# A change to a kernel

A Trainium2 kernel in raw Bass. Each change is traced through the code before it is run; then its result is given, and at the end why.

## The inputs

From the reference program:

~~~python
kernel_name = 'mk_adaln_attn_ffn_d1_seqx_r4_9a31cd'
~~~

The reference program's inputs, by name, type and shape:

~~~text
x: float32 [4, 512, 256]
cond_256: float32 [4, 64]
L0_cond_q_right: float32 [4, 64]
L0_cond_spectral_gate: float32 [1, 1, 1, 64]
L0_attn_Wq: float32 [256, 256]
L0_attn_bq: float32 [256]
L0_attn_Wk: float32 [256, 256]
L0_attn_bk: float32 [256]
L0_attn_Wv: float32 [256, 256]
L0_attn_bv: float32 [256]
L0_cond2_Wq: float32 [256, 256]
L0_cond2_Wk: float32 [256, 256]
L0_cond2_Wv: float32 [256, 256]
L0_cond2_Wo: float32 [256, 256]
L0_cond2_g1w: float32 [256, 64]
L0_cond2_g1b: float32 [256]
L0_cond2_b1w: float32 [256, 64]
L0_cond2_b1b: float32 [256]
L0_cond2_g2w: float32 [256, 64]
L0_cond2_g2b: float32 [256]
L0_cond2_b2w: float32 [256, 64]
L0_cond2_b2b: float32 [256]
L0_cond2_gate_w: float32 [1024, 256]
L0_cond2_hid_w: float32 [1024, 256]
L0_cond2_out_w: float32 [256, 1024]
L0_ffn_weight_int8: int8 [256, 256]
L0_ffn_weight_scale: float32 [256, 1]
L0_ffn_bias: float32 [256]
~~~

## The kernel

This version passes the check below. Parts that the changes do not touch are left out, as marked.

~~~python
from contextlib import ExitStack
import numpy as np
import concourse.bass as bass
from concourse import mybir
ALU = mybir.AluOpType
ACT = mybir.ActivationFunctionType
AX = mybir.AxisListType
F32 = mybir.dt.float32
F32R = mybir.dt.float32r
BF16 = mybir.dt.bfloat16
I32 = mybir.dt.int32
I8 = mybir.dt.int8
P = 128
B, T, D = 4, 512, 256
C = D // P
NT = T // P
HEADS, DH = 16, 16
HG = 4
GROUPS = HEADS // HG
HID = 1024
NF = HID // P
QD = 64
DT = 64
EPS_Q, EPS_N, EPS_S = 1e-8, 1e-6, 1e-5
MASKED = -3e38
ROUND = 1.5 * 2.0 ** 23
RSQRT_SEED = 0x5F3759DF
PARTS = 3
ROWS = DH * 6
SHIFT = 2
M_ORDER = []
# ... lines 32 to 36 left out
NM = len(M_ORDER)
M_TURN = [M_ORDER.index(("turn", g)) for g in range(GROUPS)]
STEPS = GROUPS * NT * 2
Q_AFTER_F = 2
M_BEHIND = {4: (1, 1, 1, 1, 1, 1), 5: (1, 1, 2, 1, 1, 2), 6: (1, 1, 2, 1, 1, 2), 7: (1, 1, 1, 1, 1, 1, 1, 1, 1, 1)}
PRODUCT_AT = 3
M_AHEAD = sum(sum(v) for v in M_BEHIND.values())
DOWN_LAG = 2
WARM = (14, 2, 12, 13, 4, 5, 8, 10, 12, 12, 28)
OUT_ORDER = (3, 0, 1, 2)
OUT_TILES = [(b, m, m == 1 and b != OUT_ORDER[-1]) for b in OUT_ORDER for m in range(C)]
SPREAD_AT = 1
X3_AT = (0, 3)
TURN_O = 12
X_AT = 12
STK = 16 * 6
M_AHEAD_FIRST = 27
M_PER_STEP = [2, 1, 2, 1, 2, 1, 2, 1, 2, 2, 2, 2, 3, 2, 3, 2, 2, 2, 3, 1, 1, 2, 1, 1] + [2] * 8
M_PER_STEP_FIRST = [3, 3, 3, 3, 3, 3, 4, 3, 2, 2, 2, 2, 2, 1, 2, 1, 2, 2, 2, 3, 2, 3, 2, 2] + [2] * 8
def m_bank(p, first):
    return 4 + p % (4 if first and p < M_AHEAD_FIRST else 2)
def m_schedule(first):
    at, plan = M_AHEAD_FIRST if first else M_AHEAD, []
    for t in range(STEPS):
        n = (M_PER_STEP_FIRST if first else M_PER_STEP)[t]
        plan.append(list(range(at, min(at + n, NM))))
        at = min(at + n, NM)
    return plan
def rotation_tables():
    sl = np.array([[1, -1, -1, -1], [1, 1, -1, 1], [1, 1, 1, -1], [1, -1, 1, 1]], np.float32)
    sr = np.array([[1, -1, -1, -1], [1, 1, 1, -1], [1, -1, 1, 1], [1, 1, -1, 1]], np.float32)
    conj = np.array([1, -1, -1, -1], np.float32)
    sr = sr * np.array([[conj[k ^ j] for j in range(4)] for k in range(4)], np.float32)
    return sl, sr
def build(nc, xT, rot, cst, wa, ba, bv, wq2, wo, wg, wu, wd, gbw, gbb, condT, w8, ws8, onesr, out):
    with ExitStack() as ctx:
        def sb(name, shape, dt=F32, c=ctx):
            return c.enter_context(nc.sbuf_tensor(name, shape, dt))
        def sem(name):
            return ctx.enter_context(nc.semaphore(name))
        pairs = [ctx.enter_context(nc.psum_tensor(f"banks{2 * i}{2 * i + 1}", [P, 2, 512], F32)) for i in range(4)]
        bank = [pairs[i // 2][:, i % 2, :] for i in range(8)]
# ... lines 79 to 91 left out
        gball = sb("gball", [P, B, 8])
        gb1, gb2 = sb("gb1", [P, 4]), sb("gb2", [P, 4])
        sc8 = sb("sc8", [P, 4])
        small = sb("small", [P, 80])
        xf = sb("xf", [P, C, T])
        sqr = sb("sqr", [P, 2, T])
        xh, xl = sb("xh", [P, C, T], F32R), sb("xl", [P, C, T], F32R)
        x1b, x3b = sb("x1b", [P, C, T]), sb("x3b", [P, C, T])
        vx = sb("vx", [P, NT, HEADS, 2 * DH])
        onat, oraw = sb("onat", [P, NT, D]), sb("oraw", [P, 2, T])
# ... lines 102 to 108 left out
        def scope(*tensors):
            with ExitStack() as c:
                got = [sb(*t, c=c) for t in tensors]
            return got
        h1h, h1l, h2h, h2l, sg, hf, swh, swl = scope(
            ("h1h", [P, C, T], F32R), ("h1l", [P, C, T], F32R), ("h2h", [P, C, T], F32R), ("h2l", [P, C, T], F32R),
            ("sg", [P, 2, T], F32), ("hf", [P, 2, T], F32), ("swh", [P, 3, T], F32R), ("swl", [P, 3, T], F32R))
        SL = T + 384 + 256 + 128
# ... lines 117 to 125 left out
        ctx.enter_context(nc.sbuf_tensor("region1", [P, 36 * 256], F32))
# ... lines 127 to 130 left out
        ctx.enter_context(nc.sbuf_tensor("region2", [P, 32 * 256], F32))
        (qp,) = scope(("qp", [P, 4, 3, T], BF16))
        oh, ol = scope(("oh", [P, C, T], F32R), ("ol", [P, C, T], F32R))
        q8, yt = scope(("q8", [P, B, C, T], BF16), ("yt", [P, 2, T], F32))
        ctx.enter_context(nc.sbuf_tensor("region3", [P, 12 * 256], F32))
        x1d = nc.dram_tensor("x1d", [B, P, C, T], F32).ap()
        x3d = nc.dram_tensor("x3d", [B, P, C, T], F32).ap()
        qpd = nc.dram_tensor("qpd", [C, 2, PARTS, P, T], BF16).ap()
        rowd = nc.dram_tensor("rowd", [GROUPS, SHIFT, HG * T], BF16).ap()
# ... lines 140 to 147 left out
        x1_ps, x1_ok = sem("x1_ps"), sem("x1_ok")
        nrm = [dict((n, sem(f"{n}_{k}")) for n in ("sq_ok", "sqs_ok", "sum_ps", "chain", "bc_ps", "hf_ok", "hh_ok", "hl_ok", "gb_ok")) for k in (1, 2)]
        qkv2_ps, qa_ok, r_ok, qb_ok, qc_ok, vx_ok = (sem(n) for n in ("qkv2_ps", "qa_ok", "r_ok", "qb_ok", "qc_ok", "vx_ok"))
        qp_out, stk = [sem("q_out"), sem("k_out")], [sem(f"stk{g}") for g in range(GROUPS)]
        m_ps, m_ok, nb_ok = sem("m_ps"), sem("m_ok"), sem("nb_ok")
        row_out, row_in = sem("row_out"), [sem("row_in0"), sem("row_in1")]
        st_ps, exp_ok, pv_ps, oraw_ok, ot_ps, rzo_ok, on_ok = (sem(n) for n in ("st_ps", "exp_ok", "pv_ps", "oraw_ok", "ot_ps", "rzo_ok", "on_ok"))
        of_ps, oh_ok, ol_ok, wo_ps, x2_ok = (sem(n) for n in ("of_ps", "oh_ok", "ol_ok", "wo_ps", "x2_ok"))
        g_ps, u_ps, sg_ok, hf_ok, swh_ok, swl_ok, d_ps, x3_ok, am_ok = (sem(n) for n in ("g_ps", "u_ps", "sg_ok", "hf_ok", "swh_ok", "swl_ok", "d_ps", "x3_ok", "am_ok"))
        gmax_ok, xs_ok, ra_ok, rb_ok, q8_ok, y_ps, yt_ok, y_ok = (sem(n) for n in ("gmax_ok", "xs_ok", "ra_ok", "rb_ok", "q8_ok", "y_ps", "yt_ok", "y_ok"))
        x1c_ok, y_pool = sem("x1c_ok"), sem("y_pool")
        block = ctx.enter_context(nc.Block())
        def x1_of(b):
            return x1b[:, :, :] if b == B - 1 else xr1[:, b, :, :]
        def x3_of(b):
            return x3b[:, :, :] if b == B - 1 else xr3[:, b, :, :]
        def jcols(j):
            at = sum(T - P * i for i in range(j))
            return at, at + T - P * j
        @block.sync
        def _(sp):
# ... lines 169 to 181 left out
            def row(n, g):
                sp.wait_ge(m_ok, n * NM + M_TURN[g] + 1)
                sp.dma_start(rowd[g].rearrange("s (r l) -> r s l", l=P), nb[:, g % 2, :, :]).then_inc(row_out, 16)
                sp.wait_ge(row_out, n * 16 * GROUPS + 16 * (g + 1))
                sp.dma_start(qs[ROWS:ROWS + SHIFT, HG * g:HG * (g + 1), :],
                             rowd[g].rearrange("s (h l) -> s h l", l=T)).then_inc(row_in[g % 2], 16)
            def body(old, new):
                if new is not None:
                    sp.wait_ge(x1_ok, new * 2 + 2)
                    sp.dma_start(x1d[new], x1b[:, :, :]).then_inc(x1_out, 16)
                    for ct in range(C):
                        for op in range(2):
# ... lines 194 to 197 left out
                        def stack_rows(op, g):
                            parts = qpd[ct, op].rearrange("s (d h) t -> s d h t", d=DH)[:, :, HG * (g % 2):HG * (g % 2 + 1), :]
                            stack, heads = (qs, ks)[op], slice(HG * g, HG * (g + 1))
                            if op == 0:
                                twice = parts[0:2].rearrange("s d h t -> (s d) h t").unsqueeze(0).broadcast_to([2, 2 * DH, HG, T])
                                sp.dma_start(stack[0:4 * DH, heads, :], twice).then_inc(stk[g], 16)
                            else:
                                for i in range(2):
                                    twice = parts[1 + i:2 + i].broadcast_to([2, DH, HG, T])
                                    sp.dma_start(stack[2 * DH * i:2 * DH * (i + 1), heads, :], twice).then_inc(stk[g], 16)
                            sp.dma_start(stack[4 * DH:ROWS, heads, :], parts[0:3:2]).then_inc(stk[g], 16)
                        sp.wait_ge(qp_out[0], new * 32 + 16 * ct + 16)
                        stack_rows(0, 2 * ct)
                        sp.wait_ge(qp_out[1], new * 32 + 16 * ct + 16)
                        stack_rows(1, 2 * ct)
                        stack_rows(0, 2 * ct + 1)
                        stack_rows(1, 2 * ct + 1)
                    row(new, 0)
                if new is not None:
                    row(new, 1)
                    if old is not None:
                        sp.wait_ge(x3_ok, old * 2 + 2)
                        sp.dma_start(x3d[old], x3b[:, :, :]).then_inc(x3_out, 16)
                    sp.wait_ge(nrm[0]["hh_ok"], new * 2 + 2)
                    sp.wait_ge(nrm[0]["hl_ok"], new * 2 + 2)
                    nxt = new + 1
                    sp.dma_start(xf[:, :, :], xT[nxt].rearrange("(k p) t -> p k t", p=P)).then_inc(x_in, 16)
                    row(new, 2)
                    row(new, 3)
            body(None, 0)
            with sp.Fori(0, B - 1) as i:
                body(i, i + 1)
            sp.wait_ge(pv_ps, B * STEPS)
            for b in range(B - 1):
                sp.dma_start(xr3[:, b, :, :], x3d[b]).then_inc(re_in[b], 16)
                sp.dma_start(xr1[:, b, :, :], x1d[b]).then_inc(re_in[b], 16)
            for i, (b, m, by_pool) in enumerate(OUT_TILES):
                count = sum(1 for tile in OUT_TILES[:i + 1] if tile[2] == by_pool)
                sp.wait_ge(y_pool if by_pool else y_ok, count)
                sp.dma_start(out[b, P * m:P * (m + 1), :], x1_of(b)[:, m, :]).then_inc(y_out, 16)
            sp.wait_ge(y_out, 16 * B * C)
            sp.wait_ge(x1_out, 16 * B)
            sp.wait_ge(x3_out, 16 * (B - 1))
            sp.wait_ge(x_in, 16 * (B + 1))
        @block.tensor
        def _(pe):
            def mm(o, l, r, start, stop):
                return nc.tensor.matmul(o, l, r, start=start, stop=stop)
            def mm3(o, lh, ll, rh, rl, start, stop):
                mm(o, lh, rh, start, False)
                mm(o, lh, rl, False, False)
                return mm(o, ll, rh, False, stop)
            def norm_sum(k, n, bk):
                s = nrm[k]
                pe.wait_ge(s["sqs_ok"], n + 1)
                for tt in range(NT):
                    last = mm(bank[bk][:, tt:tt + 1], sqr[:, 0, P * tt:P * (tt + 1)], onesc[:, 0:1], True, True)
                last.then_inc(s["sum_ps"], 1)
            def norm_spread(k, n, bk):
                s = nrm[k]
                pe.wait_ge(s["chain"], n * CH + CH)
                for tt in range(NT):
                    last = mm(bank[bk][:, P * tt:P * (tt + 1)], nr[:, tt:tt + 1].broadcast_to([P, P]), ident[:, :], True, True)
                last.then_inc(s["bc_ps"], 1)
            def max_entry(n, p, first):
                bk = bank[m_bank(p, first)]
                before = [i for i in range(p) if m_bank(i, first) == m_bank(p, first)]
                if before:
                    pe.wait_ge(m_ok, n * NM + before[-1] + 1)
                else:
                    pe.wait_ge(vx_ok, n * 2 + p % 2 + 1)
                kind, u = M_ORDER[p]
                if kind == "max":
                    g, c, lt = u // (HG * NT), u % (HG * NT) // NT, u % NT
                    h = HG * g + c
                    if u % (HG * NT) == 0:
                        pe.wait_ge(stk[g], n * STK + STK)
                    mm(bk[:, :], qs[0:ROWS, h, P * lt:P * (lt + 1)], ks[0:ROWS, h, :], True, True).then_inc(m_ps, 1)
                else:
                    pe.wait_ge(m_ok, n * NM + M_ORDER.index(("max", (u + 1) * HG * NT - 1)) + 1)
                    nc.tensor.transpose(bk[0:HG * NT, 0:P], nmx[:, u % 2, :], ident[:, :]).then_inc(m_ps, 1)
            def pv(n, q, between=lambda: None):
                g, mt, pair = q // 8, q % 8 // 2, q % 2
                if q % 8 == 0 and g >= 2:
                    pe.wait_ge(on_ok, n * GROUPS + g - 1)
                for j in range(2):
                    if j == 1:
                        between()
                    c = 2 * pair + j
                    last = mm(bank[6 + g % 2][32 * c:32 * c + 32, :], vx[:, mt, HG * g + c, :], p2[:, q // 2 % 4, c, :],
                              mt == 0, mt == NT - 1)
                last.then_inc(pv_ps, 1)
            def turn_o(n, g):
                pe.wait_ge(oraw_ok, n * GROUPS + g + 1)
                for lt in range(NT):
                    last = nc.tensor.transpose(bank[6 + g % 2][:, P * lt:P * (lt + 1)], oraw[:, g % 2, P * lt:P * (lt + 1)], ident[:, :])
                last.then_inc(ot_ps, 1)
            def keep_warm(n, bk):
                for _ in range(n):
                    mm(bank[bk][:, :], idle[:, 0:P], idle[:, :], True, True)
            pe.wait_ge(idle_ok, 1)
            keep_warm(WARM[0], 0)
            pe.wait_ge(su_dve, SU_MT)
            pe.wait_ge(ld_w1, 16)
            for i, (c0, c1, ct) in enumerate(W1_PIECES):
                for kt in range(C):
                    last = mm(bank[4 + i][:, 0:c1 - c0], mt_[:, kt, P * ct:P * (ct + 1)], st1[:, kt, c0:c1],
                              kt == 0, kt == C - 1)
                last.then_inc(su_pe, 1)
            pe.wait_ge(ld_misc, 16 * 6)
            def body(old, new):
                if new is not None:
                    pe.wait_ge(xh_ok, new + 1)
                    pe.wait_ge(xl_ok, new + 1)
                    if old is None:
                        pe.wait_ge(su_dve, SU_W1_QK)
                for u in range(4):
                    if old is not None and u == 1:
                        pe.wait_ge(exp_ok, old * STEPS + STEPS)
                        pv(old, STEPS - 1)
                        if new is None:
                            keep_warm(WARM[4], 4)
                    if old is not None and u == 3:
                        turn_o(old, GROUPS - 1)
                        if new is None:
                            keep_warm(WARM[5], 4)
                    if new is not None:
                        for kt in range(C):
                            last = mm3(bank[u][:, :], w1h[:, kt, P * u:P * (u + 1)], w1l[:, kt, P * u:P * (u + 1)],
                                       xh[:, kt, :], xl[:, kt, :], kt == 0, kt == C - 1)
                        last.then_inc(qkv1_ps, 1)
                if old is not None:
                    pe.wait_ge(on_ok, old * GROUPS + GROUPS)
                    for ct in range(C):
                        for lt in range(NT):
                            last = nc.tensor.transpose(bank[6 + ct][:, P * lt:P * (lt + 1)], onat[:, lt, P * ct:P * (ct + 1)], ident[:, :])
                        last.then_inc(of_ps, 1)
                if new is not None:
                    if old is None:
                        pe.wait_ge(su_dve, SU_W1)
                    for vv in range(2):
                        for j in range(2):
                            tt = 2 * vv + j
                            for kt in range(C):
                                last = mm3(bank[4 + vv][:, D * j:D * (j + 1)], xh[:, kt, P * tt:P * (tt + 1)], xl[:, kt, P * tt:P * (tt + 1)],
                                           w1h[:, kt, 2 * D:3 * D], w1l[:, kt, 2 * D:3 * D], kt == 0, kt == C - 1)
                        last.then_inc(qkv1_ps, 1)
                if new is None:
                    keep_warm(WARM[6], 4)
                if old is not None:
                    pe.wait_ge(oh_ok, old * 2 + 2)
                    pe.wait_ge(ol_ok, old * 2 + 2)
                    for m in range(C):
                        for kt in range(C):
                            last = mm3(bank[6 + m][:, :], woh[:, kt, P * m:P * (m + 1)], wol[:, kt, P * m:P * (m + 1)],
                                       oh[:, kt, :], ol[:, kt, :], kt == 0, kt == C - 1)
                        last.then_inc(wo_ps, 1)
                if new is not None:
                    pe.wait_ge(qk1l_ok, new * 4 + 4)
                    for jt in range(NT):
                        for ct in range(C):
                            last = mm3(bank[jt][:, 0:T - P * jt], q1h[:, 2 + ct, P * jt:P * (jt + 1)], q1l[:, 2 + ct, P * jt:P * (jt + 1)],
                                       q1h[:, ct, P * jt:T], q1l[:, ct, P * jt:T], ct == 0, ct == C - 1)
                        last.then_inc(lg_ps, 1)
                if new is None:
                    keep_warm(WARM[7], 4)
                if old is not None:
                    norm_sum(1, old, 6)
                if new is None:
                    keep_warm(WARM[8], 4)
                if new is not None:
                    pe.wait_ge(vt_ok, new * 2 + 2)
                    for m in range(C):
                        for kt in range(C):
                            mm3(bank[4 + m][:, :], mih[:, kt, P * m:P * (m + 1)], mil[:, kt, P * m:P * (m + 1)],
                                xh[:, kt, :], xl[:, kt, :], kt == 0, False)
                    pe.wait_ge(v1h_ok, new * 2 + 2)
                    pe.wait_ge(v1l_ok, new * 2 + 2)
                    for jt in range(NT):
                        if old is not None and jt == SPREAD_AT:
                            norm_spread(1, old, 6)
                        pe.wait_ge(ph_ok, new * NT + jt + 1)
                        pe.wait_ge(pl_ok, new * NT + jt + 1)
                        a, b = jcols(jt)
                        for m in range(C):
                            last = mm3(bank[4 + m][:, P * jt:T], v1h[:, jt, P * m:P * (m + 1)], v1l[:, jt, P * m:P * (m + 1)],
                                       ph[:, a:b], pl[:, a:b], False, jt == NT - 1)
                            if jt == NT - 1:
                                last.then_inc(x1_ps, 1)
                else:
                    norm_spread(1, old, 6)
                    keep_warm(WARM[9], 4)
                def down(f, slot, half=range(C)):
                    pe.wait_ge(swh_ok, old * NF + f + 1)
                    pe.wait_ge(swl_ok, old * NF + f + 1)
                    for m in half:
                        last = mm3(bank[6 + m][:, :], wdh[:, f, P * m:P * (m + 1)], wdl[:, f, P * m:P * (m + 1)],
                                   swh[:, f % 3, :], swl[:, f % 3, :], f == 0, f == NF - 1)
                        if m == C - 1:
                            last.then_inc(d_ps, 1)
                        m_behind(min(f + DOWN_LAG, NF - 1), slot + m)
                if old is not None:
                    if new is None or not isinstance(old, int):
                        pe.wait_ge(su_pool, SU_POOL)
                ahead = iter(range(M_AHEAD))
                def m_behind(f, slot):
                    if new is not None and old is not None and f in M_BEHIND and slot < len(M_BEHIND[f]):
                        for _ in range(M_BEHIND[f][slot]):
                            max_entry(new, next(ahead), False)
                def qk2(u):
                    op, ct = u % 2, u // 2
                    if u >= 2:
                        pe.wait_ge(r_ok, new * 4 + u - 1)
                    c0 = D * op + P * ct
                    for kt in range(C):
                        if u == 0:
                            pe.wait_ge(nrm[0]["hh_ok"], new * 2 + kt + 1)
                            pe.wait_ge(nrm[0]["hl_ok"], new * 2 + kt + 1)
                        last = mm3(bank[4 + u % 2][:, :], w2h[:, kt, c0:c0 + P], w2l[:, kt, c0:c0 + P],
                                   h1h[:, kt, :], h1l[:, kt, :], kt == 0, kt == C - 1)
                    last.then_inc(qkv2_ps, 1)
                for f in range(NF):
                    for j, (wh, wl, s) in enumerate(((wgh, wgl, g_ps), (wuh, wul, u_ps))):
                        if old is not None and f >= 2:
                            pe.wait_ge(sg_ok if j == 0 else hf_ok, old * NF + f - 1)
                        for kt in range(C):
                            if old is not None:
                                if f == 0 and j == 0:
                                    pe.wait_ge(nrm[1]["hh_ok"], old * 2 + kt + 1)
                                    pe.wait_ge(nrm[1]["hl_ok"], old * 2 + kt + 1)
                                last = mm3(bank[2 * (f % 2) + j][:, :], wh[:, kt, P * f:P * (f + 1)], wl[:, kt, P * f:P * (f + 1)],
                                           h2h[:, kt, :], h2l[:, kt, :], kt == 0, kt == C - 1)
                                if kt == C - 1:
                                    last.then_inc(s, 1)
                            m_behind(f, 2 * j + kt)
                    if f == 0 and old is None:
                        pe.wait_ge(ld_gb, 16 * 3)
                        for i in range(8):
                            last = mm(bank[7][:, 4 * i:4 * i + 4], gbwt[:, i // 2, P * (i % 2):P * (i % 2 + 1)], condt[:, :], True, True)
                        last.then_inc(su_pe, 1)
                        keep_warm(WARM[1], 6)
                    if f == 0 and new is not None:
                        norm_sum(0, new, 4)
                    if f == 0 and old is None:
                        keep_warm(WARM[2], 6)
                    if f == 1 and new is not None:
                        norm_spread(0, new, 4)
                    if f == 1 and old is None:
                        keep_warm(WARM[3], 6)
                    if f == Q_AFTER_F and new is not None:
                        if old is None:
                            pe.wait_ge(su_dve, SU_W2)
                        qk2(0)
                        qk2(1)
                    between = f == Q_AFTER_F and new is not None
                    if old is not None and f >= DOWN_LAG:
                        down(f - DOWN_LAG, 4, range(1) if between else range(C))
                    if between:
                        qk2(2)
                        qk2(3)
                        if old is not None:
                            down(f - DOWN_LAG, 4, range(1, C))
                        for vv in range(2):
                            pe.wait_ge(r_ok, new * 4 + 3 + vv)
                            for j in range(2):
                                tt = 2 * vv + j
                                for kt in range(C):
                                    last = mm3(bank[4 + vv][:, D * j:D * (j + 1)], h1h[:, kt, P * tt:P * (tt + 1)], h1l[:, kt, P * tt:P * (tt + 1)],
                                               w2h[:, kt, 2 * D:3 * D], w2l[:, kt, 2 * D:3 * D], kt == 0, kt == C - 1)
                            last.then_inc(qkv2_ps, 1)
                if old is not None:
                    down(NF - 2, 6)
                    down(NF - 1, 8)
                if new is None:
                    return
                if old is None:
                    for p in range(M_AHEAD_FIRST):
                        max_entry(new, p, True)
                if old is not None:
                    pe.wait_ge(hf_ok, old * NF + NF)
                plan = m_schedule(old is None)
                for t in range(STEPS):
                    g, mt, pair = t // 8, t % 8 // 2, t % 2
                    if t % 8 == 0:
                        pe.wait_ge(row_in[g % 2], new * 32 + 16 * (g // 2 + 1))
                    if t >= 2:
                        pe.wait_ge(exp_ok, new * STEPS + t - 1)
                    entries = iter(plan[t])
                    def one_max():
                        p = next(entries, None)
                        if p is not None:
                            max_entry(new, p, old is None)
                    for j in range(2):
                        h = HG * g + 2 * pair + j
                        last = mm(bank[2 * (t % 2) + j][:, :], ks[:, h, P * mt:P * (mt + 1)], qs[:, h, :], True, True)
                        if j == 0 and t % 2 == 1:
                            one_max()
# ... lines 495 to 497 left out
                    if t in (2, 10) and old is not None:
                        pe.wait_ge(x3_ok, old * 2 + (1 if t == 2 else 2))
                    if t >= 2:
                        pv(new, t - 2, one_max if t % 2 == 0 else lambda: None)
                    for _ in plan[t]:
                        one_max()
# ... lines 504 to 512 left out
            for i, b in enumerate(OUT_ORDER):
                pe.wait_ge(q8_ok, i + 1)
                for m in range(C):
                    for kt in range(C):
                        last = mm(bank[2 * i + m][:, :], w8b[:, kt, P * m:P * (m + 1)], q8[:, b, kt, :], kt == 0, kt == C - 1)
                    last.then_inc(y_ps, 1)
        @block.scalar
        def _(act):
            def copy(o, i):
                return nc.scalar.activation(o, i, ACT.Copy)
            act.wait_ge(x_in, 16)
            copy(xh[:, :, :], xf[:, :, :]).then_inc(xh_ok, 1)
# ... lines 525 to 533 left out
            def body(old, new):
# ... lines 535 to 541 left out
                if old is not None:
                    for ct in range(C):
                        act.wait_ge(of_ps, old * 2 + ct + 1)
                        copy(oh[:, ct, :], bank[6 + ct][:, :]).then_inc(oh_ok, 1)
                if new is not None:
                    for vv in range(2):
                        act.wait_ge(vt_ok, new * 2 + vv + 1)
                        copy(v1h[:, 2 * vv:2 * vv + 2, :], vt[:, 2 * vv:2 * vv + 2, :]).then_inc(v1h_ok, 1)
                if old is not None:
                    for m in range(C):
                        act.wait_ge(x2_ok, old * 2 + m + 1)
                        nc.scalar.activation(sqr[:, m, :], x3b[:, m, :], ACT.Square).then_inc(nrm[1]["sq_ok"], 1)
                if new is not None:
                    def scaled(jt):
                        a, b = jcols(jt)
                        act.wait_ge(rz1_ok, new * NT + jt + 1)
                        nc.scalar.activation(ph[:, a:b], pf[:, a:b], ACT.Copy, scale=rz1[:, jt:jt + 1]).then_inc(ph_ok, 1)
# ... lines 559 to 568 left out
                def norm_high(k, n, gb, high):
                    for ct in range(C):
                        act.wait_ge(nrm[k]["hf_ok"], n * 2 + ct + 1)
                        nc.scalar.activation(high[:, ct, :], xf[:, ct, :], ACT.Identity, bias=gb[:, 2 + ct:3 + ct]).then_inc(nrm[k]["hh_ok"], 1)
                if old is not None:
                    norm_high(1, old, gb2, h2h)
                if new is not None:
                    for m in range(C):
                        act.wait_ge(x1_ps, new * 2 + m + 1)
                        nc.scalar.activation(sqr[:, m, :], bank[4 + m][:, :], ACT.Square).then_inc(nrm[0]["sq_ok"], 1)
                def silu(f):
                    act.wait_ge(g_ps, old * NF + f + 1)
                    if f >= 2:
                        act.wait_ge(hf_ok, old * NF + f - 1)
                    nc.scalar.activation(sg[:, f % 2, :], bank[2 * (f % 2)][:, :], ACT.Silu).then_inc(sg_ok, 1)
                def high(f):
                    act.wait_ge(hf_ok, old * NF + f + 1)
                    if f >= 3:
                        act.wait_ge(d_ps, old * NF + f - 2)
                    copy(swh[:, f % 3, :], hf[:, f % 2, :]).then_inc(swh_ok, 1)
                for f in range(NF):
                    if f == Q_AFTER_F and new is not None:
                        norm_high(0, new, gb1, h1h)
                    if old is not None:
                        silu(f)
# ... lines 594 to 602 left out
                        def second(u):
                            act.wait_ge(r_ok, new * 4 + u + 1)
                            copy(qp[:, u, 1, :], sqr[:, u % 2, :]).then_inc(qb_ok, 1)
# ... lines 606 to 615 left out
                if new is None:
                    return
                for t in range(STEPS):
                    act.wait_ge(st_ps, new * STEPS + t + 1)
# ... lines 620 to 644 left out
        def _(dve):
            def tt(o, a, b, op):
                return nc.vector.tensor_tensor(o, a, b, op)
            def rsqrt(x, y, s, base):
                w = x.shape[1]
                nc.vector.tensor_scalar(y.bitcast(I32), x.bitcast(I32), -0.5, float(RSQRT_SEED), ALU.mult, ALU.add).then_inc(s, 1)
                at = base + 1
                for _ in range(3):
# ... lines 653 to 658 left out
                    at = at + 3
                return at
            def norm_rsqrt(k, n, bk):
                s = nrm[k]
                dve.wait_ge(s["sum_ps"], n + 1)
                nc.vector.tensor_scalar(nxs, bank[bk][:, 0:NT], 1.0 / D, EPS_N, ALU.mult, ALU.add).then_inc(s["chain"], 1)
                dve.wait_ge(s["chain"], n * CH + 1)
                rsqrt(nxs, nr, s["chain"], n * CH + 1)
            def norm_apply(k, n, bk, src, gb):
                s = nrm[k]
                if k == 0:
                    dve.wait_ge(x1_ok, n * 2 + 2)
                dve.wait_ge(s["gb_ok"], n + 1)
                dve.wait_ge(s["bc_ps"], n + 1)
                for ct in range(C):
                    nc.vector.scalar_tensor_tensor(xf[:, ct, :], src[:, ct, :], gb[:, ct:ct + 1], bank[bk][:, :],
                                                   ALU.mult, ALU.mult).then_inc(s["hf_ok"], 1)
            def norm_low(k, n, gb, high, low):
                s = nrm[k]
                for ct in range(C):
                    dve.wait_ge(s["hh_ok"], n * 2 + ct + 1)
                    nc.vector.scalar_tensor_tensor(low[:, ct, :], xf[:, ct, :], gb[:, 2 + ct:3 + ct], high[:, ct, :].bitcast(F32),
                                                   ALU.add, ALU.subtract).then_inc(s["hl_ok"], 1)
            def normalise(n, g):
                dve.wait_ge(ot_ps, n * GROUPS + g + 1)
                rzo = rzos[g % 2]
                o = bank[6 + g % 2][:, :].rearrange("p (t c e) -> p t c e", t=NT, c=HG)
                nc.vector.reciprocal(rzo.rearrange("p (t c e) -> p t c e", t=NT, e=1), o[:, :, :, DH:DH + 1]).then_inc(rzo_ok, 1)
                dve.wait_ge(rzo_ok, n * GROUPS + g + 1)
                tt(onat[:, :, HG * DH * g:HG * DH * (g + 1)].rearrange("p t (c e) -> p t c e", c=HG), o[:, :, :, 0:DH],
                   rzo.rearrange("p (t c e) -> p t c e", t=NT, e=1).broadcast_to([P, NT, HG, DH]), ALU.mult).then_inc(on_ok, 1)
            def max_entry(n, p, first):
# ... lines 691 to 693 left out
                if kind == "max":
                    i = u % (HG * NT)
                    nc.vector.tensor_reduce(nmx[:, u // (HG * NT) % 2, i:i + 1], bk[:, :], AX.X, ALU.max, negate=True).then_inc(m_ok, 1)
                else:
                    if u >= 2:
                        dve.wait_ge(row_out, n * 16 * GROUPS + 16 * (u - 1))
# ... lines 700 to 704 left out
            def done(ins):
                ins.then_inc(su_dve, 1)
                k[0] += 1
                return k[0]
            def step(ins):
                dve.wait_ge(su_dve, done(ins))
# ... lines 711 to 753 left out
            def body(old, new):
                def low1(u):
                    dve.wait_ge(qk1h_ok, new * 4 + u + 1)
                    nc.vector.scalar_tensor_tensor(q1l[:, u, :], bank[u][:, :], bqk[:, u:u + 1], q1h[:, u, :].bitcast(F32),
                                                   ALU.add, ALU.subtract).then_inc(qk1l_ok, 1)
                if new is not None:
                    if old is not None:
                        nc.vector.tensor_copy(gb1[:, :].unsqueeze(1), gball[:, bass.ds(new, 1), 0:4]).then_inc(nrm[0]["gb_ok"], 1)
                    low1(0)
                    low1(1)
                if old is not None:
                    nc.vector.tensor_copy(gb2[:, :].unsqueeze(1), gball[:, bass.ds(old, 1), 4:8]).then_inc(nrm[1]["gb_ok"], 1)
                    normalise(old, GROUPS - 1)
                if new is not None:
                    low1(2)
                    low1(3)
                if old is not None:
                    for ct in range(C):
                        dve.wait_ge(oh_ok, old * 2 + ct + 1)
                        tt(ol[:, ct, :], bank[6 + ct][:, :], oh[:, ct, :].bitcast(F32), ALU.subtract).then_inc(ol_ok, 1)
                if new is not None:
                    for vv in range(2):
# ... lines 776 to 778 left out
                if old is not None:
                    for m in range(C):
                        dve.wait_ge(wo_ps, old * 2 + m + 1)
                        tt(x3b[:, m, :], bank[6 + m][:, :], x1b[:, m, :], ALU.add).then_inc(x2_ok, 1)
                def column_max(jt):
                    dve.wait_ge(lg_ps, new * NT + jt + 1)
                    tt(bank[jt][:, 0:P], bank[jt][:, 0:P], mask[:, :], ALU.add).then_inc(masked_ok, 1)
                    dve.wait_ge(masked_ok, new * NT + jt + 1)
                    nc.vector.tensor_reduce(nm1[:, jt:jt + 1], bank[jt][:, 0:T - P * jt], AX.X, ALU.max, negate=True).then_inc(nm1_ok, 1)
                def column_sum(jt):
                    dve.wait_ge(p1_ok, new * NT + jt + 1)
                    nc.vector.reciprocal(rz1[:, jt:jt + 1], z1[:, jt:jt + 1]).then_inc(rz1_ok, 1)
                def low_p(jt):
                    a, b = jcols(jt)
                    dve.wait_ge(ph_ok, new * NT + jt + 1)
                    nc.vector.scalar_tensor_tensor(pl[:, a:b], pf[:, a:b], rz1[:, jt:jt + 1], ph[:, a:b].bitcast(F32),
                                                   ALU.mult, ALU.subtract).then_inc(pl_ok, 1)
                if new is not None:
                    column_max(0)
                if old is not None:
                    dve.wait_ge(nrm[1]["sq_ok"], old * 2 + 2)
                    tt(sqr[:, 0, :], sqr[:, 0, :], sqr[:, 1, :], ALU.add).then_inc(nrm[1]["sqs_ok"], 1)
                if new is not None:
                    column_max(1)
                    column_max(2)
                    column_sum(0)
                    column_max(3)
                    column_sum(1)
                    low_p(0)
                if old is not None:
                    norm_rsqrt(1, old, 6)
                if new is not None:
                    column_sum(2)
                    low_p(1)
                    column_sum(3)
                    low_p(2)
                    low_p(3)
                if new is None:
                    dve.wait_ge(xl_ok, B + 1)
                if old is not None:
                    norm_apply(1, old, 6, x3b, gb2)
                    norm_low(1, old, gb2, h2h, h2l)
                def product(f):
                    dve.wait_ge(sg_ok, old * NF + f + 1)
                    dve.wait_ge(u_ps, old * NF + f + 1)
                    if f >= 2:
                        dve.wait_ge(swh_ok, old * NF + f - 1)
                        dve.wait_ge(swl_ok, old * NF + f - 1)
                    tt(hf[:, f % 2, :], bank[2 * (f % 2) + 1][:, :], sg[:, f % 2, :], ALU.mult).then_inc(hf_ok, 1)
                if new is not None:
                    dve.wait_ge(nrm[0]["sq_ok"], new * 2 + 1)
                    nc.vector.tensor_copy(x1b[:, 0, :], bank[4][:, :]).then_inc(x1_ok, 1)
                    dve.wait_ge(nrm[0]["sq_ok"], new * 2 + 2)
                    tt(sqr[:, 0, :], sqr[:, 0, :], sqr[:, 1, :], ALU.add).then_inc(nrm[0]["sqs_ok"], 1)
                    nc.vector.tensor_copy(x1b[:, 1, :], bank[5][:, :]).then_inc(x1_ok, 1)
                if old is None:
                    dve.wait_ge(su_pe, 1 + len(W1_PIECES))
                    dve.wait_ge(ld_gb, 16 * 3)
                    tt(gball[:, :, :], bank[7][:, 0:32].rearrange("p (i b) -> p b i", b=B), gbbt[:, :].unsqueeze(1).broadcast_to([P, B, 8]), ALU.add).then_inc(su_dve, 1)
                    dve.wait_ge(su_dve, SU_ALL + 1)
                    nc.vector.tensor_copy(gb1[:, :], gball[:, 0, 0:4]).then_inc(nrm[0]["gb_ok"], 1)
                ahead = iter(range(M_AHEAD))
                def m_behind(f, a, b):
                    if new is not None and old is not None and f in M_BEHIND:
                        for _ in range(sum(M_BEHIND[f][a:b])):
                            max_entry(new, next(ahead), False)
                for f in range(NF):
                    m_behind(f, 0, PRODUCT_AT)
                    if old is not None:
                        product(f)
                    if f == 0 and new is not None:
                        norm_rsqrt(0, new, 4)
                    if f == 1 and new is not None:
                        norm_apply(0, new, 4, x1b, gb1)
                        norm_low(0, new, gb1, h1h, h1l)
                    if f == Q_AFTER_F and new is not None:
                        def third(u):
                            dve.wait_ge(qb_ok, new * 4 + u + 1)
                            dve.wait_ge(r_ok, new * 4 + u + 1)
                            tt(qp[:, u, 2 - 2 * (u % 2), :], sqr[:, u % 2, :], qp[:, u, 1, :], ALU.subtract).then_inc(qc_ok, 1)
                        for u in range(4):
                            dve.wait_ge(qa_ok, new * 4 + u + 1)
                            if u >= 2:
                                dve.wait_ge(qb_ok, new * 4 + u - 1)
                                dve.wait_ge(qc_ok, new * 4 + u - 1)
                            tt(sqr[:, u % 2, :], bank[4 + u % 2][:, :], qp[:, u, 2 * (u % 2), :], ALU.subtract).then_inc(r_ok, 1)
                            if u == 1:
                                third(0)
                                third(1)
                        third(2)
                        third(3)
                    m_behind(f, PRODUCT_AT, None)
                if old is None:
                    for p in range(M_AHEAD_FIRST):
                        max_entry(new, p, True)
                def down_added(m):
                    if m == 0:
                        dve.wait_ge(d_ps, old * NF + NF)
                    tt(x3b[:, m, :], bank[6 + m][:, :], x3b[:, m, :], ALU.add).then_inc(x3_ok, 1)
                def largest():
                    dve.wait_ge(x3_ok, old * 2 + 2)
                    nc.vector.tensor_reduce(acur, x3b[:, :, :], AX.XY, ALU.max, apply_absolute_value=True).then_inc(am_ok, 1)
                    dve.wait_ge(am_ok, old * 2 + 1)
                    tt(amax, amax, acur, ALU.max).then_inc(am_ok, 1)
                if new is None:
                    for m in range(C):
                        down_added(m)
                    largest()
                    return
                plan = m_schedule(old is None)
                for t in range(STEPS):
                    for p in plan[t]:
                        max_entry(new, p, old is None)
                    if old is not None and t in X3_AT:
                        down_added(X3_AT.index(t))
                    if t > TURN_O and (t - TURN_O) % 8 == 1:
                        normalise(new, (t - TURN_O) // 8)
                    if t == STEPS - 8 and old is not None:
                        largest()
                dve.wait_ge(x1_out, new * 16 + 16)
                if old is not None:
                    dve.wait_ge(x3_out, old * 16 + 16)
# ... lines 901 to 910 left out
            def scale_and_round(k):
                b = OUT_ORDER[k]
                x = x3_of(b)
                if b != B - 1:
                    dve.wait_ge(re_in[b], 32)
                nc.vector.tensor_scalar(x, x, xinv, ROUND, ALU.mult, ALU.add).then_inc(ra_ok, 1)
            def whole(k):
                dve.wait_ge(ra_ok, k + 1)
                b = OUT_ORDER[k]
                nc.vector.tensor_scalar(q8[:, b, :, :], x3_of(b), ROUND, 127.0, ALU.subtract, ALU.min).then_inc(rb_ok, 1)
            def clamp(k):
                dve.wait_ge(rb_ok, k + 1)
                b = OUT_ORDER[k]
                nc.vector.tensor_scalar(q8[:, b, :, :], q8[:, b, :, :], -128.0, None, ALU.max).then_inc(q8_ok, 1)
            def finish(i):
                b, m, _ = OUT_TILES[i]
                x1 = x1_of(b)[:, m, :]
                dve.wait_ge(x1c_ok, B * C)
                dve.wait_ge(y_ps, i + 1)
                nc.vector.scalar_tensor_tensor(x1, bank[i][:, :], rzos[0][:, m:m + 1], x1, ALU.mult, ALU.add).then_inc(y_ok, 1)
            def finish_batch(k):
                for i in range(C * k, C * (k + 1)):
                    if not OUT_TILES[i][2]:
                        finish(i)
# ... lines 935 to 944 left out
        def _(pool):
            def low(o, a, b):
                return nc.gpsimd.tensor_tensor(o, a, b, ALU.subtract)
            stage = [x3b[:, 0, :], x3b[:, 1, :]]
            chunks = []
# ... lines 950 to 955 left out
            def load(i):
                dst = stage[i % 2] if chunks[i][3] is None else stage[i % 2].rearrange("p (f o) -> p f o", o=D)
                pool.dma_start(dst, chunks[i][0]).then_inc(ld_st[i % 2], 16)
            nc.gpsimd.memset(vx[:, :, :, :], 1.0).then_inc(su_pool, 1)
# ... lines 960 to 967 left out
            def split(i):
                pool.wait_ge(ld_st[i % 2], 16 * (i // 2 + 1))
                _, wh, wl, dd = chunks[i]
                src = stage[i % 2] if dd is None else stage[i % 2].rearrange("p (f o) -> p f o", o=D)
                nc.gpsimd.tensor_scalar(wh, src, 0.0, 1.0, ALU.add, ALU.mult).then_inc(su_pool, 1)
                pool.wait_ge(su_pool, SU_POOL_W8 + 1 + 2 * i)
                low(wl, src, wh.bitcast(F32)).then_inc(su_pool, 1)
                if i + 2 < len(chunks):
                    pool.wait_ge(su_pool, SU_POOL_W8 + 2 + 2 * i)
                    load(i + 2)
# ... lines 978 to 993 left out
            def low_h(old, f):
                pool.wait_ge(swh_ok, old * NF + f + 1)
                low(swl[:, f % 3, :], hf[:, f % 2, :], swh[:, f % 3, :].bitcast(F32)).then_inc(swl_ok, 1)
# ... lines 997 to 1010 left out
CH = 11
SU_MT = 19
SU_MI = 21
# ... lines 1014 to 1016 left out
SU_ALL = 29
SU_POOL_W8 = 3
SU_POOL = SU_POOL_W8 + 2 * 12
W1_PIECES = [(c0, c1, ct) for c0, c1 in ((0, 2 * D), (2 * D, 3 * D)) for ct in range(C)]
def kernel(**inputs):
# ... lines 1022 to 1032 left out
        for kt in range(2):
# ... lines 1034 to 1045 left out
    for kt in range(2):
# ... lines 1047 to 1068 left out
    }
    nc = bacc.Bacc("TRN2", target_bir_lowering=False, num_devices=1)
    args = [nc.dram_tensor(n, a.shape, mybir.dt.from_np(a.dtype), kind="ExternalInput").ap() for n, a in arrays.items()]
    out = nc.dram_tensor("out", (B, D, T), F32, kind="ExternalOutput").ap()
    build(nc, *args, out)
    res = run_bass_kernel_spmd(nc, [arrays], core_ids=[0])
    return cc(np.asarray(res.results[0]["out"]).transpose(0, 2, 1))
~~~

## The check

Each version is built for the chip and then run in the instruction-level simulator with its race detector on. The run must end, and the outputs must be finite and agree with the reference within bounds. A version can fail by a data race, a semaphore race, a deadlock, NaN or inf, wrong values, a read of memory that it has not written, or a refusal by the build. The simulator fills memory that was never written with NaN and refuses most reads of bytes that still belong to an earlier tile. The race detector takes semaphore waits and drains, with what follows from them, as order. Queue order serves between TensorE's matmuls and transposes, except in the row-tile case below; on another engine it does not order a compute instruction's write after an earlier compute instruction's read, whatever the distance. It also counts as data races, when nothing orders them, two engines on one PSUM bank and 32-partition quadrant, reads included; two matmuls from different row tiles of one tiling mode into one bank and quadrant; and two Pool instructions in which different Q7 cores both read or both write the same 16 partitions, the cores being counted from each operand's start partition. A wait on an engine's compute instruction covers its earlier compute instructions. Most reads of SBUF or PSUM bytes last written under another tensor's name are refused, padding included.

## Change 1, to the kernel above

~~~diff
--- before.py
+++ after.py
@@ -243,10 +243,12 @@
         def _(pe):
             def mm(o, l, r, start, stop):
                 return nc.tensor.matmul(o, l, r, start=start, stop=stop)
-            def mm3(o, lh, ll, rh, rl, start, stop):
+            def mm3(o, lh, ll, rh, rl, start, stop, rl_ready=None):
                 mm(o, lh, rh, start, False)
-                mm(o, lh, rl, False, False)
-                return mm(o, ll, rh, False, stop)
+                mm(o, ll, rh, False, False)
+                if rl_ready:
+                    pe.wait_ge(*rl_ready)
+                return mm(o, lh, rl, False, stop)
             def norm_sum(k, n, bk):
                 s = nrm[k]
                 pe.wait_ge(s["sqs_ok"], n + 1)
@@ -345,12 +347,13 @@
                 if new is None:
                     keep_warm(WARM[6], 4)
                 if old is not None:
-                    pe.wait_ge(oh_ok, old * 2 + 2)
-                    pe.wait_ge(ol_ok, old * 2 + 2)
                     for m in range(C):
                         for kt in range(C):
+                            pe.wait_ge(oh_ok, old * 2 + kt + 1)
+                            if kt == 0:
+                                pe.wait_ge(ol_ok, old * 2 + m + 1)
                             last = mm3(bank[6 + m][:, :], woh[:, kt, P * m:P * (m + 1)], wol[:, kt, P * m:P * (m + 1)],
-                                       oh[:, kt, :], ol[:, kt, :], kt == 0, kt == C - 1)
+                                       oh[:, kt, :], ol[:, kt, :], kt == 0, kt == C - 1, (ol_ok, old * 2 + kt + 1))
                         last.then_inc(wo_ps, 1)
                 if new is not None:
                     pe.wait_ge(qk1l_ok, new * 4 + 4)
@@ -412,9 +415,9 @@
                     for kt in range(C):
                         if u == 0:
                             pe.wait_ge(nrm[0]["hh_ok"], new * 2 + kt + 1)
-                            pe.wait_ge(nrm[0]["hl_ok"], new * 2 + kt + 1)
                         last = mm3(bank[4 + u % 2][:, :], w2h[:, kt, c0:c0 + P], w2l[:, kt, c0:c0 + P],
-                                   h1h[:, kt, :], h1l[:, kt, :], kt == 0, kt == C - 1)
+                                   h1h[:, kt, :], h1l[:, kt, :], kt == 0, kt == C - 1,
+                                   (nrm[0]["hl_ok"], new * 2 + kt + 1) if u == 0 else None)
                     last.then_inc(qkv2_ps, 1)
                 for f in range(NF):
                     for j, (wh, wl, s) in enumerate(((wgh, wgl, g_ps), (wuh, wul, u_ps))):
@@ -424,9 +427,9 @@
                             if old is not None:
                                 if f == 0 and j == 0:
                                     pe.wait_ge(nrm[1]["hh_ok"], old * 2 + kt + 1)
-                                    pe.wait_ge(nrm[1]["hl_ok"], old * 2 + kt + 1)
                                 last = mm3(bank[2 * (f % 2) + j][:, :], wh[:, kt, P * f:P * (f + 1)], wl[:, kt, P * f:P * (f + 1)],
-                                           h2h[:, kt, :], h2l[:, kt, :], kt == 0, kt == C - 1)
+                                           h2h[:, kt, :], h2l[:, kt, :], kt == 0, kt == C - 1,
+                                           (nrm[1]["hl_ok"], old * 2 + kt + 1) if f == 0 and j == 0 else None)
                                 if kt == C - 1:
                                     last.then_inc(s, 1)
                             m_behind(f, 2 * j + kt)
~~~

### Trace

1. The hunks, in order.
- `mm3`: the order becomes lh·rh, ll·rh, lh·rl. An optional wait precedes the third matmul, and `stop` moves onto it.
- Wo projection: the waits `oh_ok` and `ol_ok` at old*2+2 become `oh_ok` per kt, `ol_ok` at m+1 when kt is 0, and `ol_ok` at kt+1 inside `mm3`. Banks 6 and 7, buffers oh and ol.
- `qk2`: the `hl_ok` wait of norm 0 moves inside `mm3`, for u == 0 only. Banks 4 and 5, buffers h1h and h1l.
- Gate/up: the `hl_ok` wait of norm 1 moves inside `mm3`, for f == 0 and j == 0. Banks 0 and 1, buffers h2h and h2l.

2. `mm3` arithmetic. The same three products are summed. `start` stays on the first matmul issued, and the Trainium skill's PSUM page says the first matmul of a group clears the bits and later ones add. All three write one output, so reordering the last two changes only rounding. Calls that pass no tuple, such as the logits, v1·p and `down`, get no added wait; their operands were waited for before the call. Stationary and moving operands keep their slots. Closed by the unchanged operand pairs.

3. Wo, with old = 0. PE transposes write bank 6 (ct 0) and bank 7 (ct 1). ACT runs `copy(oh[:, ct, :], bank[6 + ct][:, :])` and DVE runs `tt(ol[:, ct, :], bank[6 + ct][:, :], oh..., ALU.subtract)`. Can the matmuls overwrite a bank that is still being read?
- m=0, kt=0: waits `oh_ok` >= 1 and `ol_ok` >= 1. Both readers of bank 6 are finished, and oh[0] and ol[0] are written.
- m=0, kt=1: waits `oh_ok` >= 2, two matmuls on oh[1], then `ol_ok` >= 2 before ol[1] is read. DVE may still read bank 7 meanwhile, but the target is bank 6.
- m=1, kt=0: waits `ol_ok` >= 2 before bank 7 is first written; `oh_ok` >= 2 was already passed.
At old = 2 the values are 5 and 6, with the same shape. The `ol_ok` wait at m+1 closes the bank question.

4. Could the Wo waits block? DVE issues both ol subtractions before its `wo_ps` wait, and ACT issues both oh copies after `of_ps`, which precedes these matmuls on PE. No wait asks for more than 2 per pass, as before. `wo_ps` still rides on the last matmul of each m, after all ol reads.

5. Gate/up at f=0, j=0, old = 0. PE waits `hh_ok` >= 1, runs two matmuls into bank 0, then `hl_ok` >= 1, then the third; kt=1 uses 2. For j=1 both h2l halves are already covered. What did the earlier `hl_ok` wait order besides h2l? It covered all earlier DVE work: `column_max`, the low products and both `norm_apply` reads.
- Bank 0: its logits readers on DVE precede `norm_apply(1, old, 6, ...)`. ACT's `norm_high` ct 0 waits for `hf_ok` >= 1, the first `norm_apply`, so `hh_ok` carries that DVE work. Printed ACT work before `norm_high` is carried by ACT's own increment; the softmax lines there are left out.
- Bank 6, read by `norm_apply` for norm 1, is not written by gate/up. Its next writer is `down(0)` at f=2, which waits `swh_ok`. That increment follows `hf_ok` of `product(0)`, later on DVE than both `norm_apply` instructions.
This place holds.

6. `qk2(0)`, first pass (old None, new = 0). Its target is `bank[4 + u % 2]`, bank 4 for u=0. The previous contents of bank 4 come from `norm_spread(0, new, 4)` at f == 1, the broadcast of the norm factor. Its reader is DVE's `norm_apply(0, new, 4, x1b, gb1)`, two instructions:
`scalar_tensor_tensor(xf[:, ct, :], src[:, ct, :], gb[:, ct:ct + 1], bank[bk][:, :], ...).then_inc(s["hf_ok"], 1)`.
Both ct = 0 and ct = 1 read the whole of bank 4, raising `hf_ok` to 1 and then 2. `norm_low` comes after both and raises `hl_ok`.

7. Question: what now orders the ct = 1 read of bank 4 before the first matmul of `qk2(0)`? Before the change, PE waited `hl_ok` >= 1, which comes from `norm_low` ct 0, later on DVE than both reads, and so covered them. After the change, PE waits only `hh_ok` >= new*2+1 = 1. That increment comes from ACT's `norm_high` ct 0, which does `act.wait_ge(nrm[k]["hf_ok"], n * 2 + ct + 1)`, i.e. `hf_ok` >= 1. Only the ct = 0 read stands behind it. PE may then issue `mm(o, lh, rh, start, False)` into bank 4 while DVE still reads bank 4 for ct = 1. The new `hl_ok` wait arrives two matmuls later.

8. Does another wait close this path?
- PE, first pass, waits `su_dve` at `SU_W2` beforehand. Its value is left out, but every printed `su_dve` increment, the one toward `SU_ALL + 1` included, precedes the f loop's `norm_apply` on DVE. It cannot cover a later read.
- `r_ok` is waited only for u >= 2.
- `chain` in `norm_spread` precedes the read, and `bc_ps` runs from PE to DVE.
- kt=1 waits `hh_ok` >= 2, which does imply the second read, but only after kt=0 has written bank 4 twice.

9. Later pass, new = 1, old = 0. At f=2 PE's gate/up waits are `sg_ok` >= old*NF+1 and `hf_ok` >= old*NF+1, so `product(0)`. DVE order is `product(1)`, `norm_apply`, `norm_low`, then f=2's entries and `product(2)`. The `max_entry` entries behind f=4 to 7 come later. ACT calls `norm_high(0, ...)` first thing at f=2. An ACT wait on `product(2)` before that, in left-out lines, would be circular, since `norm_low` waits `hh_ok`. Waits on `product(1)` or earlier stand before the reads. new = 3 has the same shape: `hh_ok` >= 7 gives `hf_ok` >= 7, while the ct = 1 read gives 8.

10. Data check for the same place. h1l[kt] is written by `norm_low` with `hl_ok` and read after the moved wait; u=1..3 read it after both halves. `h1h` is covered by `hh_ok`. Bank 5, target of u=1, had its readers before `norm_apply`. Only the bank 4 read by `norm_apply` ct 1 is exposed.

11. Weighing. Matmul values, Wo banks, gate banks and wait counts hold, with no cycle seen. The one fault is the removed `hl_ok` wait at `qk2(0)`: it also guarded bank 4 against the second `norm_apply` read. The Trainium skill's PSUM page states that a TensorE write and a VectorE read of one bank and quadrant at once is a collision that the hardware does not arbitrate. The pair lacks ordering in every pass, the first included, and the detector judges order rather than luck of timing. The forecast is a data race on bank 4 between `qk2(0)`'s first matmuls and DVE's `norm_apply` for ct = 1.

Verdict before the run: it fails with a data race (chance of passing: 4 in 100).

### Result

The version failed with a data race.

~~~text
PsumBankConflict: PSUM bank conflict (core 0): PE WRITE(banks45) and the earlier DVE READ(banks45) both use PSUM bank 4, partitions 0-31, and nothing orders them: the earlier instruction is DVE instruction #70 and engine PE is only synchronized with DVE instructions through #69.
Prior Instruction I-2936 : DVE TensorScalarPtr out=[dt.float32@xf_set+512:[[1024, 128], [1, 512]]] in=[dt.float32@x1b_set+512:[[1024, 128], [1, 512]], dt.float32@gb1_set+1:[[4, 128], [1, 1]], dt.float32@banks45_set:[[1024, 128], [1, 512]]] op0=AluOpType.mult reverse0=False op1=AluOpType.mult reverse1=False apply_transpose=False is_tensor_scalar_addr=False is_scalar_tensor_tensor=True is_tensor_tensor_scan=False negate_second_output=False  update:S[hf_ok_1]++1
Current Instruction I-480 :  PE Matmult wait:S[hh_ok_1]>=1 out=[dt.float32@banks45_set:[[1024, 128], [1, 512]]] in=[dt.float32r@h1h_set:[[1024, 128], [1, 512]], dt.float32r@w2h_set:[[1536, 128], [1, 128]]] start_tensor_calc=True stop_tensor_calc=False tile_size=(128, 128) tile_position=(0, 0) 
~~~

## Trying a fix

Step 7 already found this fault. In the message, DVE #70 is `norm_apply` at ct = 1 (`xf_set+512`, `gb1_set+1`), reading `banks45_set`. PE, at `hh_ok_1` >= 1, is synchronized only through #69. A repair can put both bank reads before `qk2(0)` starts.

~~~diff
--- before.py
+++ after.py
@@ -413,4 +413,6 @@
                         pe.wait_ge(r_ok, new * 4 + u - 1)
                     c0 = D * op + P * ct
+                    if u == 0:
+                        pe.wait_ge(nrm[0]["hf_ok"], new * 2 + 2)
                     for kt in range(C):
                         if u == 0:
~~~

`hf_ok` at new * 2 + 2 is reached only when both `norm_apply` reads are done, so bank 4 is free before `qk2(0)` writes it, while `h1l` keeps its late wait. Neither `norm_apply` instruction needs `qk2`, so no cycle appears. The next pass's increments wait for a later `bc_ps` from PE, so the count cannot race. Wo and gate/up held in steps 3 to 5. What remains is a hidden fault there involving left-out lines. Chance of passing: 92 in 100.

The patched version passed the check.

The run confirms that the Wo and gate/up hunks, together with the patched `qk2`, pass in the simulator; no run tested a hunk alone, and the patched version was not run on a chip. The patch cures the fault. It gives up the overlap of `qk2(0)`'s first matmuls with the ct = 1 `norm_apply`; its first two can still precede `norm_low`. The printed code shows no other place to mend.

## Why change 1 failed

The rule that decides the case is in the check and on the PSUM page of the Trainium skill: a TensorE write and a VectorE read may not meet on one bank and quadrant. Before the change, the `hl_ok` wait in front of the first matmul also guarded the bank. Hardware does not arbitrate, so a chip is exposed whenever the two overlap (not run).

The trace in hindsight. The forecast before the first run was right, and step 7 decided it.

Step 8 is false in "only after kt=0 has written bank 4 twice": kt=0 issues three matmuls before kt=1's wait; two precede the `hl_ok` wait.

Step 9 is false in "then f=2's entries and `product(2)`": `M_BEHIND` has keys 4 to 7, so DVE has no entries at f=2 before `product(2)`.

Neither changes the finding. Step 5 leans on left-out softmax lines, step 8 on the unprinted `SU_W2`, step 9 on left-out ACT lines. The failing result settles the first pass. The patched version's pass agrees with steps 3 to 5, in the simulator; the later-pass race of step 9 was not shown by a run.

To carry over. When a wait on a data operand is moved past the first matmul of a group, list what else it ordered, especially another engine's remaining reads of the PSUM bank that matmul writes, and check that the waits left in front cover the last of them.
